# A change to a kernel

A Trainium2 kernel in Tile for eight cores. Each change is traced through the code before it is run; then its result is given, and at the end why.

## The inputs

From the reference program:

~~~python
kernel_name = 'mk_seq_postln_d1_jaxref_r8_66d5f3'
~~~

The reference program's inputs, by name, type and shape, before any split over the cores:

~~~text
L0_attn_x: bfloat16 [2, 2048, 128]
L0_attn_ln_gamma: bfloat16 [128]
L0_attn_ln_beta: bfloat16 [128]
L0_attn_in_proj_w: bfloat16 [512, 128]
L0_attn_conv_w: bfloat16 [256, 1, 4]
L0_attn_conv_b: bfloat16 [256]
L0_attn_x_proj_w: bfloat16 [96, 256]
L0_attn_dt_proj_w: bfloat16 [256, 64]
L0_attn_dt_proj_b: bfloat16 [256]
L0_attn_A_log: bfloat16 [256, 16]
L0_attn_D: bfloat16 [256]
L0_attn_out_proj_w: bfloat16 [128, 256]
L0_ffn_Wg: bfloat16 [128, 8]
L0_ffn_bg: bfloat16 [8]
L0_ffn_W1: bfloat16 [8, 128, 512]
L0_ffn_b1: bfloat16 [8, 512]
L0_ffn_W2: bfloat16 [8, 512, 128]
L0_ffn_b2: bfloat16 [8, 128]
~~~

## The kernel

This version passes the check below.

~~~python
import numpy as np
import ml_dtypes
import concourse.bass as bass
import concourse.tile as tile
from concourse import mybir
F32 = mybir.dt.float32
BF = mybir.dt.bfloat16
HF = mybir.dt.float16
ACTF = mybir.ActivationFunctionType
ALU = mybir.AluOpType
ALL8 = [list(range(8))]
def input_shard_spec():
    return {"L0_attn_x": ("core_a", None, None)}
def _tables():
    un = np.zeros((128, 4, 2, 128))
    red = np.zeros((128, 4, 2, 128))
    for b in range(2):
        for c in range(4):
            for h in range(2):
                for a in range(16):
                    for nh in range(2):
                        src = b * 64 + c * 16 + a
                        dst = nh * 64 + b * 32 + h * 16 + a
                        un[src, c, h, dst] = 1
                        red[dst, c, h, src] = 1
    first = np.zeros((128, 512))
    first[:, 0:128] = np.eye(128)
    first[:, 128:256] = 2 * np.eye(128)
    first[:, 256:320] = np.vstack([np.eye(64), np.eye(64)])
    first[:, 384:512] = np.eye(128, k=-1)
    first[0, 384:511] -= 1
    bf = ml_dtypes.bfloat16
    return first.astype(bf), un.reshape(128, 1024).astype(bf), red.reshape(128, 1024).astype(bf)
def kernel(tc, ins, outs):
    nc = tc.nc
    I = {k.replace("L0_attn_", "").replace("L0_ffn_", "f_"): v for k, v in ins.items()}
    I = {k: v[tuple(slice(None) for _ in v.shape)] for k, v in I.items()}
    out = outs[0][:, :, :]
    first_np, un_np, red_np = _tables()
    t_first = nc.inline_tensor(first_np, name="t_first")
    t_un = nc.inline_tensor(un_np, name="t_un")
    t_red = nc.inline_tensor(red_np, name="t_red")
    t_mask = nc.inline_tensor(np.array([[0.0], [1.0], [1.0], [1.0]], np.float32), name="t_mask")
    pid = nc.sync.partition_id()
    c = pid % 4
    from contextlib import ExitStack
    with ExitStack() as st:
        W = st.enter_context(tc.tile_pool(name="w", bufs=1))
        S = st.enter_context(tc.tile_pool(name="s", bufs=1))
        R = st.enter_context(tc.tile_pool(name="r", bufs=2))
        D = st.enter_context(tc.tile_pool(name="dr", bufs=1, space=bass.MemoryType.DRAM))
        PA = st.enter_context(tc.tile_pool(name="pa", bufs=2, space=bass.MemoryType.PSUM))
        PB = st.enter_context(tc.tile_pool(name="pb", bufs=2, space=bass.MemoryType.PSUM))
        PC = st.enter_context(tc.tile_pool(name="pc", bufs=1, space=bass.MemoryType.PSUM))
        PD = st.enter_context(tc.tile_pool(name="pd", bufs=2, space=bass.MemoryType.PSUM))
        PE_ = st.enter_context(tc.tile_pool(name="pe", bufs=1, space=bass.MemoryType.PSUM))
        xt = S.tile([128, 4, 128], BF, name="xt")
        xh = S.tile([12, 128], BF, name="xh")
        tab = W.tile([128, 512], BF, name="tab")
        w1p = W.tile([128, 8, 512], HF, name="w1p")
        pre = W.tile([128, 2], F32, name="pre")
        eps6 = W.tile([128, 1], F32, name="eps6")
        identb, id2, redA, shift = tab[:, 0:128], tab[:, 128:256], tab[:, 256:384], tab[:, 384:512]
        win = W.tile([128, 2, 2, 128], BF, name="win")
        cw = W.tile([128, 2, 4], BF, name="cw")
        vec = W.tile([128, 8], BF, name="vec")
        xpw = W.tile([96, 256], BF, name="xpw")
        dtw = W.tile([128, 2, 64], BF, name="dtw")
        opw = W.tile([128, 256], BF, name="opw")
        alog = W.tile([128, 8], BF, name="alog")
        unw = W.tile([128, 8, 128], BF, name="unw")
        redw = W.tile([128, 8, 128], BF, name="redw")
        maskt = W.tile([128, 1], F32, name="maskt")
        w1 = W.tile([128, 8, 512], BF, name="w1")
        w2 = W.tile([128, 8, 4, 128], BF, name="w2")
        b2 = W.tile([128, 8, 128], BF, name="b2")
        wg = W.tile([128, 8], BF, name="wg")
        wgf = W.tile([128, 8], F32, name="wgf")
        warm = W.tile([128, 512], BF, name="warm")
        identh = W.tile([128, 128], HF, name="identh")
        identf = W.tile([128, 128], F32, name="identf")
        xperm = W.tile([96, 96], BF, name="xperm")
        vecf = W.tile([128, 8], F32, name="vecf")
        ones_b = W.tile([128, 128], BF, name="ones_b")
        nhalf = W.tile([128, 8], F32, name="nhalf")
        dg = W.tile([128, 8, 128], BF, name="dg")
        wz = W.tile([128, 2, 128], HF, name="wz")
        xpt = W.tile([128, 2, 96], BF, name="xpt")
        dtt = W.tile([64, 2, 128], BF, name="dtt")
        owt = W.tile([128, 2, 128], BF, name="owt")
        A = W.tile([128, 8], F32, name="A")
        st6 = S.tile([128, 5, 6], F32, name="st6")
        mv = S.tile([128, 5, 2], F32, name="mv")
        rstd = S.tile([128, 5], F32, name="rstd")
        hT = S.tile([128, 4, 131], HF, name="hT")
        uc = S.tile([128, 2, 4, 128], HF, name="uc")
        sz = S.tile([128, 2, 4, 128], BF, name="sz")
        xd = S.tile([96, 512], HF, name="xd")
        dd = S.tile([128, 4, 2, 2, 128], BF, name="dd")
        uD = S.tile([128, 2, 4, 128], BF, name="uD")
        NA = 3
        ab = [S.tile([128, 8, 514], F32, name=f"ab{i}") for i in range(NA)]
        dbb = [S.tile([128, 8, 514], BF, name=f"dbb{i}") for i in range(2)]
        hsb = [S.tile([128, 8, 514], BF, name=f"hsb{i}") for i in range(2)]
        bcb = [S.tile([128, 2, 8, 512], HF, name=f"bcb{i}") for i in range(2)]
        zt = ab[2][:, 0:2, 2:514]
        xn = bcb[1][:, 0, 0:2, :].rearrange("p j t -> p (j t)")[:, 0:640].rearrange("p (k t) -> p k t", k=5)
        wconv = bcb[1][:, 1, 0:2, :].rearrange("p h (k d) -> p h k d", k=4)
        rc = [S.tile([128, 2, 2, 128], BF, name=f"rc{k}") for k in range(4)]
        bcd = [D.tile([32, 8, 128], HF, name=f"bcd{k}") for k in range(4)]
        yr = [S.tile([128, 256], BF, name=f"yr{k}") for k in range(4)]
        ev = [D.tile([8, 128, 128], BF, name=f"ev{k}") for k in range(4)]
        x1e = S.tile([128, 4, 129], F32, name="x1e")
        x1 = x1e[:, :, 0:128]
        x1T = S.tile([128, 4, 128], HF, name="x1T")
        acc = S.tile([128, 4, 128], F32, name="acc")
        wgt = S.tile([128, 4, 8], F32, name="wgt")
        fo = S.tile([128, 4, 128], BF, name="fo")
        shared = [t[:] for t in rc + bcd + yr + ev]
        EN = mybir.EngineType
        with tc.collective(replica_groups=ALL8, shared_outs=shared, sems=16) as cc, tc.manual_schedule(
            engines={EN.Pool, EN.DVE, EN.Activation, EN.PE, EN.SP}
        ):
            sm = cc.sems
            x = I["x"]
            ap = bass.AP
            nc.scalar.dma_start(out=cw[:], in_=I["conv_w"].rearrange("(h p) o k -> p h (o k)", p=128))
            nc.scalar.dma_start(out=tab[:], in_=t_first[:, :])
            nc.scalar.dma_start(out=win[:].rearrange("p q h m -> p (q h) m"), in_=I["in_proj_w"].rearrange("(g p) m -> p g m", p=128))
            v0 = x[0, bass.ds(c * 128, 128), :]
            nc.sync.dma_start(
                out=xt[:], in_=ap(v0.tensor, v0.offset, [[128, 128], [512 * 128, 4], [1, 128]], runtime_checks=v0.runtime_checks)
            )
            vh = x[0, bass.ds(c * 128 + 509, 3), :]
            nc.sync.dma_start(
                out=xh[3:12, :], in_=ap(vh.tensor, vh.offset, [[512 * 128, 3], [128, 3], [1, 128]], runtime_checks=vh.runtime_checks)
            )
            nc.sync.dma_start(out=xh[0:3, :], in_=x[0, bass.ds((c * 128 + 2045) % 2048, 3), :])
            nc.scalar.dma_start(out=xpw[:], in_=I["x_proj_w"][:, :])
            nc.scalar.dma_start(out=dtw[:], in_=I["dt_proj_w"].rearrange("(h p) m -> p h m", p=128))
            for i, nm in enumerate(["ln_gamma", "ln_beta"]):
                nc.gpsimd.dma_start(out=vec[:, i : i + 1], in_=I[nm].unsqueeze(1))
            for i, nm in enumerate(["conv_b", "dt_proj_b", "D"]):
                nc.gpsimd.dma_start(out=vec[:, 2 + 2 * i : 4 + 2 * i], in_=I[nm].rearrange("(h p) -> p h", p=128))
            nc.sync.dma_start(out=maskt[:], in_=t_mask[bass.ds(c, 1), :].to_broadcast([128, 1]))
            w2v = I["f_W2"].rearrange("e (q h) d -> h e q d", h=128)
            nc.sync.dma_start(out=unw[:].rearrange("p a b -> p (a b)"), in_=t_un[:, :])
            nc.sync.dma_start(out=w1[:], in_=I["f_W1"].rearrange("e d h -> d e h"))
            nc.sync.dma_start(out=w2[:, 0:4], in_=w2v[:, 0:4])
            for nh in range(2):
                for b in range(2):
                    va = I["A_log"][bass.ds(pid * 16, 16), nh * 8 : nh * 8 + 8]
                    nc.sync.dma_start(
                        out=alog[nh * 64 + b * 32 : nh * 64 + b * 32 + 32, :],
                        in_=ap(va.tensor, va.offset, [[128 * 16, 2], [16, 16], [1, 8]], runtime_checks=va.runtime_checks),
                    )
            nc.scalar.dma_start(out=opw[:], in_=I["out_proj_w"][:, :])
            nc.vector.memset(warm[:], 0.0)
            scr = [PD.tile([128, 512], F32, name="pd")[:]]
            def keep(n):
                for _ in range(n):
                    nc.tensor.matmul(scr[0], warm[:, 0:128], warm[:, 0 : scr[0].shape[-1]], start=scr[0].shape[-1] == 512, stop=scr[0].shape[-1] == 512, skip_group_check=True)
            keep(10)
            nc.gpsimd.memset(nhalf[:], -0.5)
            nc.gpsimd.memset(eps6[:], 1e-6)
            nc.scalar.activation(pre[:, 0:1], warm[:, 0:1], ACTF.Sqrt)
            nc.gpsimd.tensor_copy(vecf[:], vec[:])
            for t in ab:
                nc.gpsimd.memset(t[:, :, 0:2], 0.0)
            for t in dbb:
                nc.gpsimd.memset(t[:, :, 0:2], 0.0)
            nc.gpsimd.memset(ones_b[:], 1.0)
            nc.gpsimd.memset(x1e[:, :, 128:129], 1.0)
            nc.gpsimd.memset(b2[:], 0.0)
            nc.gpsimd.dma_start(out=w1p[127:128], in_=I["f_b1"].unsqueeze(0))
            nc.gpsimd.dma_start(out=wgf[127:128], in_=I["f_bg"].unsqueeze(0))
            nc.vector.tensor_copy(identh[:], identb)
            nc.vector.tensor_copy(identf[:], identb)
            nc.vector.tensor_copy(xperm[:, 0:64], identb[0:96, 0:64])
            nc.vector.tensor_copy(
                xperm[:, 64:96].rearrange("p (n q j) -> p n q j", n=2, q=2),
                identb[0:96, 64:96].rearrange("p (q n j) -> p n q j", n=2, q=2),
            )
            nc.vector.memset(mv[:, 4, :], 1.0)
            nc.vector.tensor_tensor(
                out=dg[:],
                in0=identb.unsqueeze(1).to_broadcast([128, 8, 128]),
                in1=cw[:].rearrange("p h k -> p (h k)").unsqueeze(2).to_broadcast([128, 8, 128]),
                op=ALU.mult,
            )
            for h in range(2):
                ps = PA.tile([128, 4, 128], F32, name="ps")
                nc.tensor.matmul(ps[:], win[:, 0, h, :], dg[:, 4 * h : 4 * h + 4, :], start=True, stop=True)
                if h == 0:
                    nc.scalar.copy(wconv[:, h], ps[:])
            pw_ = PC.tile([128, 4, 128], F32, name="py")
            for h in range(2):
                nc.tensor.matmul(pw_[:, h, :], win[:, 1, h, :], identb, start=True, stop=True)
            for k in range(4):
                nc.vector.bn_stats(st6[:, k, :], xt[:, k, :])
            nc.vector.bn_stats(st6[0:12, 4, :], xh[:])
            for k in range(4):
                nc.vector.bn_aggr(mv[:, k, :], st6[:, k, :])
            nc.vector.bn_aggr(mv[0:12, 4, :], st6[0:12, 4, :])
            nc.scalar.activation(rstd[:], mv[:, :, 1], ACTF.Sqrt, bias=eps6[:, 0:1])
            nc.scalar.copy(wconv[:, 1], ps[:])
            nc.vector.tensor_copy(wz[:], pw_[:, 0:2, :])
            nc.vector.reciprocal(rstd[:], rstd[:])
            pe1 = PE_.tile([128, 4, 128], F32, name="pe")
            for h in range(2):
                nc.tensor.matmul(pe1[:, h, 0:96], xpw[:, h * 128 : h * 128 + 128], xperm[0:96, 0:96], start=True, stop=True)
                nc.tensor.matmul(pe1[0:64, 2 + h, :], dtw[:, h, :], identb, start=True, stop=True)
            for h in range(2):
                nc.tensor.matmul(pw_[:, 2 + h, :], opw[:, h * 128 : h * 128 + 128], identb, start=True, stop=True)
            nc.scalar.copy(xpt[:], pe1[:, 0:2, 0:96])
            nc.scalar.copy(dtt[:], pe1[0:64, 2:4, :])
            nc.scalar.activation(pre[:, 1:2], warm[:, 0:1], ACTF.Silu)
            keep(4)
            for k in range(4):
                nc.vector.tensor_scalar(xn[:, k, :], xt[:, k, :], mv[:, k, 0:1], rstd[:, k : k + 1], ALU.subtract, ALU.mult)
            nc.vector.tensor_scalar(xn[0:12, 4, :], xh[:], mv[0:12, 4, 0:1], rstd[0:12, 4:5], ALU.subtract, ALU.mult)
            nc.vector.tensor_scalar_mul(owt[:], pw_[:, 2:4, :], 0.5)
            ps = PD.tile([128, 4, 128], F32, name="pd")
            for k in range(4):
                nc.tensor.matmul(ps[:, k, :], xn[:, k, :], identh[:], start=True, stop=True)
            ps2 = PE_.tile([128, 512], F32, name="pe")
            nc.tensor.matmul(ps2[:, 0:12], xn[0:12, 4, :], identh[0:12, 0:12], start=True, stop=True)
            keep(4)
            nc.vector.tensor_scalar(hT[:, 0:2, 3:131], ps[:, 0:2], vecf[:, 0:1], vecf[:, 1:2], ALU.mult, ALU.add)
            nc.scalar.activation(hT[:, 2:4, 3:131], ps[:, 2:4], ACTF.Identity, bias=vecf[:, 1:2], scale=vecf[:, 0:1])
            nc.vector.tensor_scalar(
                hT[:, :, 0:3], ps2[:, 0:12].rearrange("p (k t) -> p k t", k=4), vecf[:, 0:1], vecf[:, 1:2], ALU.mult, ALU.add
            )
            nc.vector.tensor_scalar_mul(hT[:, 0, 0:3], hT[:, 0, 0:3], maskt[:, 0:1])
            pz = [PC.tile([128, 512], F32, name="py"), PE_.tile([128, 512], F32, name="pe")]
            px = PD.tile([128, 512], F32, name="pd")
            n0 = n1 = 0
            def send_bc(k):
                return cc.remote_dma_broadcast_einops(
                    bcd[k][:], xd[64:96, k * 128 : k * 128 + 128], remote_sem=sm[k], repeat="R n t -> S n R t"
                )
            def send_rc(k):
                return cc.remote_dma_broadcast_einops(
                    rc[k][:].rearrange("p a b d -> p (a b d)"),
                    dd[:, k].rearrange("p a b d -> p (a b d)"),
                    remote_sem=sm[4 + k],
                    rearrange="R (S a) f -> S (R a) f",
                    sizes={"a": 16},
                )
            for h in range(2):
                nc.tensor.matmul(pz[h][:], wz[:, h, :], hT[:, :, 3:131], start=True, stop=True)
                nc.scalar.activation(zt[:, h], pz[h][:], ACTF.Tanh, scale=0.5)
                nc.vector.scalar_tensor_tensor(
                    sz[:, h].rearrange("p k t -> p (k t)"), zt[:, h], 1.0, pz[h][:], ALU.add, ALU.mult
                )
            pcv = [PA.tile([128, 4, 128], F32, name="ps") for _ in range(2)]
            for i in range(2):
                for h in range(2):
                    for kk in range(4):
                        nc.tensor.matmul(
                            pcv[i][:, 2 * h : 2 * h + 2],
                            wconv[:, h, kk, :],
                            hT[:, 2 * i : 2 * i + 2, kk : kk + 128],
                            start=(kk == 0),
                            stop=(kk == 3),
                        )
            for i in range(2):
                for h in range(2):
                    nc.scalar.activation(uc[:, h, 2 * i : 2 * i + 2], pcv[i][:, 2 * h : 2 * h + 2], ACTF.Silu, bias=vecf[:, 2 + h : 3 + h])
                for h in range(2):
                    nc.tensor.matmul(px[0:96, i * 256 : i * 256 + 256], xpt[:, h, :], uc[:, h, 2 * i : 2 * i + 2], start=(h == 0), stop=(h == 1))
                if i == 0:
                    nc.vector.tensor_copy(xd[64:96, 0:128], px[64:96, 0:128])
                    n0 = send_bc(0)
                nc.vector.tensor_copy(xd[0:64, i * 256 : i * 256 + 256], px[0:64, i * 256 : i * 256 + 256])
            nc.vector.tensor_copy(xd[64:96, 128:512], px[64:96, 128:512])
            for i in range(2):
                ps = PA.tile([128, 4, 128], F32, name="ps")
                for h in range(2):
                    nc.tensor.matmul(ps[:, 2 * h : 2 * h + 2], dtt[:, h, :], xd[0:64, i * 256 : i * 256 + 256], start=True, stop=True)
                for h in range(2):
                    nc.scalar.activation(dd[:, 2 * i : 2 * i + 2, 0, h, :], ps[:, 2 * h : 2 * h + 2], ACTF.Softplus, bias=vecf[:, 4 + h : 5 + h])
                nc.vector.tensor_tensor(
                    out=dd[:, 2 * i : 2 * i + 2, 1, :, :],
                    in0=dd[:, 2 * i : 2 * i + 2, 0, :, :],
                    in1=uc[:, :, 2 * i : 2 * i + 2, :].rearrange("p h k t -> p k h t"),
                    op=ALU.mult,
                )
                for k in (2 * i, 2 * i + 1):
                    n1 = send_rc(k)
                if i == 0:
                    for k in range(1, 4):
                        send_bc(k)
            for k in range(4):
                cc.wait_inc(sm[k], n0, acquire=[bcd[k][:]])
                cc.wait_inc(sm[4 + k], n1, acquire=[rc[k][:]])
            for h in range(2):
                nc.vector.tensor_scalar_mul(uD[:, h], uc[:, h], vecf[:, 6 + h : 7 + h])
            nc.vector.tensor_tensor(out=uD[:], in0=uD[:], in1=sz[:], op=ALU.mult)
            scr[0] = PD.tile([128, 512], F32, name="pd")[:]
            keep(7)
            nc.scalar.activation(A[:], alog[:], ACTF.Exp)
            nc.vector.tensor_scalar_mul(A[:], A[:], -1.0)
            def load_moe():
                nc.sync.dma_start(out=b2[0:1], in_=I["f_b2"].unsqueeze(0))
                nc.sync.dma_start(out=wg[:], in_=I["f_Wg"][:, :])
            def shift_w1(e):
                p = PA.tile([128, 512], F32, name="ps")
                nc.tensor.matmul(p[:], shift, w1[:, e, :], start=True, stop=True)
                nc.scalar.copy(w1p[0:127, e, :], p[0:127])
            def load_bc(k, q, lo=0, hi=8):
                bc = bcb[k % 2]
                for nh in range(2):
                    for b in range(2):
                        p0 = nh * 64 + b * 32
                        src = bcd[k][q * 8 + nh * 16 + lo : q * 8 + nh * 16 + hi, 4 * b : 4 * b + 4, :]
                        src = src.rearrange("n c t -> n (c t)").unsqueeze(0).to_broadcast([32, hi - lo, 512])
                        nc.sync.dma_start(out=bc[p0 : p0 + 32, q, lo:hi], in_=src)
            pdl = {}
            dut = {}
            pdu = {}
            def unperm_u(k):
                pdu[k] = PA.tile([128, 512], F32, name="ps")
                unperm_(k, 1, pdu[k])
                dut[k] = R.tile([128, 512], BF, name="du", bufs=4)
                nc.scalar.copy(dut[k][:], pdu[k][:])
            def unperm_d(k):
                pdl[k] = PB.tile([128, 512], F32, name="pb")
                unperm_(k, 0, pdl[k])
            def unperm_(k, q, pp):
                for c4 in range(4):
                    for h in range(2):
                        nc.tensor.matmul(
                            pp[:, c4 * 128 : c4 * 128 + 128], unw[:, c4 * 2 + h, :], rc[k][:, q, h, :], start=(h == 0), stop=(h == 1)
                        )
            def exp_(n):
                k, j = divmod(n, 8)
                nc.scalar.activation(ab[k % NA][:, j, 2:514], pdl[k][:], ACTF.Exp, scale=A[:, j : j + 1])
            def db(p, eng):
                k, q = divmod(p, 4)
                eng.tensor_tensor(
                    out=dbb[k % 2][:, 2 * q : 2 * q + 2, 2:514],
                    in0=dut[k][:].unsqueeze(1).to_broadcast([128, 2, 512]),
                    in1=bcb[k % 2][:, 0, 2 * q : 2 * q + 2],
                    op=ALU.mult,
                )
            def db1(j):
                nc.vector.tensor_tensor(out=dbb[0][:, j, 2:514], in0=dut[0][:], in1=bcb[0][:, 0, j], op=ALU.mult)
            def col(p):
                k, q = divmod(p, 4)
                if k:
                    f = nc.vector.tensor_copy if k == 1 else nc.scalar.copy
                    f(dbb[k % 2][:, 2 * q : 2 * q + 2, 1:2], hsb[(k - 1) % 2][:, 2 * q : 2 * q + 2, 513:514])
            def scan(n):
                k, j = divmod(n, 8)
                nc.vector.tensor_tensor_scan(hsb[k % 2][:, j], ab[k % NA][:, j], dbb[k % 2][:, j], 0.0, ALU.mult, ALU.add)
            def hc2(n):
                k, j = divmod(n, 8)
                nc.vector.tensor_tensor(
                    out=dbb[k % 2][:, j : j + 2, 2:514], in0=hsb[k % 2][:, j : j + 2, 2:514], in1=bcb[k % 2][:, 1, j : j + 2], op=ALU.mult
                )
            def hcs(ms):
                ms = list(ms)
                while ms:
                    if len(ms) > 1 and ms[1] == ms[0] + 1:
                        hc2(ms[0])
                        ms = ms[2:]
                    else:
                        hc(ms.pop(0), nc.vector)
            def hc(n, eng):
                k, j = divmod(n, 8)
                eng.tensor_tensor(out=dbb[k % 2][:, j, 2:514], in0=hsb[k % 2][:, j, 2:514], in1=bcb[k % 2][:, 1, j], op=ALU.mult)
            py = {}
            cnt = {}
            def red(n):
                k, j = divmod(n, 8)
                i = cnt.get(k, 0)
                cnt[k] = i + 1
                if n >= 29:
                    for h in range(2):
                        for c4 in range(4):
                            nc.tensor.matmul(
                                py[k][:, h * 128 : h * 128 + 128],
                                redw[:, c4 * 2 + h, :],
                                dbb[k % 2][:, j, 2 + c4 * 128 : 2 + c4 * 128 + 128],
                                start=False,
                                stop=(n == 31 and c4 == 3 and h == 1),
                                skip_group_check=True,
                            )
                    if n == 31:
                        ycopy(k, py[k])
                    return
                last = 7 if k < 3 else 4
                if i == 0:
                    py[k] = PC.tile([128, 512], F32, name="py")
                p = py[k]
                nc.tensor.matmul(p[:], redA, dbb[k % 2][:, j, 2:514], start=(i == 0), stop=(i == last))
                if i == last:
                    ya = R.tile([128, 512], BF, name="ya")
                    nc.scalar.copy(ya[:], p[:])
                    py[k] = ya
            def ycopy(k, p):
                ys = R.tile([128, 256], BF, name="ys")
                nc.scalar.copy(ys[:], p[:, 0:256])
                py[k] = ys
            def red2(k):
                p = PA.tile([128, 512], F32, name="ps") if k < 3 else PC.tile([128, 512], F32, name="py")
                for h in range(2):
                    for c4 in range(4):
                        nc.tensor.matmul(
                            p[:, h * 128 : h * 128 + 128],
                            redw[:, c4 * 2 + h, :],
                            py[k][:, c4 * 128 : c4 * 128 + 128],
                            start=(c4 == 0 and h == 0),
                            stop=(k < 3 and c4 == 3 and h == 1),
                            skip_group_check=True,
                        )
                if k == 3:
                    py[k] = p
                    return
                ycopy(k, p)
            def ysend(k):
                n = cc.remote_dma_broadcast_einops(yr[k][:], py[k][:], remote_sem=sm[8 + k], rearrange="R (S a) f -> S (R a) f", sizes={"a": 16})
                cc.wait_inc(sm[8 + k], n, acquire=[yr[k][:]])
            s3 = {}
            ygs = {}
            def s3a(k):
                yg = R.tile([128, 2, 128], BF, name="yg")
                nc.vector.tensor_tensor(out=yg[:], in0=yr[k][:].rearrange("p (h t) -> p h t", h=2), in1=sz[:, :, k, :], op=ALU.mult)
                ygs[k] = yg
            def s3a_pre(k):
                po = PE_.tile([128, 512], F32, name="pe")
                po = po[:, 0:128]
                nc.tensor.matmul(po, id2, xt[:, k, :], start=True, stop=False)
                for h in range(2):
                    nc.tensor.matmul(po, uD[:, h, k, :], owt[:, h, :], start=False, stop=False)
                s3[k] = po
            def s3a_pe(k):
                po, yg = s3[k], ygs[k]
                for h in range(2):
                    nc.tensor.matmul(po, yg[:, h, :], owt[:, h, :], start=False, stop=(h == 1))
                s3[k] = po
            def ln_stats(src):
                s6 = R.tile([128, 6], F32, name="s6")
                m2 = R.tile([128, 2], F32, name="m2")
                nc.vector.bn_stats(s6[:], src)
                nc.vector.bn_aggr(m2[:], s6[:])
                rs = R.tile([128, 1], F32, name="rs")
                nc.vector.tensor_scalar_add(rs[:], m2[:, 1:2], 1e-5)
                nc.gpsimd.tensor_tensor(out=rs[:], in0=rs[:], in1=nhalf[:, 0:1], op=ALU.pow)
                return m2, rs
            def s3b(k):
                s3[k] = (s3[k],) + ln_stats(s3[k])
            def s3c(k):
                po, m2, rs = s3[k]
                nc.vector.tensor_scalar(x1[:, k, :], po, m2[:, 0:1], rs[:, 0:1], ALU.subtract, ALU.mult)
            def s3c_pe(k):
                pt = PE_.tile([128, 512], F32, name="pe")[:, 0:128]
                nc.tensor.transpose(pt, x1e[:, k, 1:129], identf[:])
                x1Tf = R.tile([128, 128], F32, name="x1Tf")
                nc.scalar.copy(x1T[:, k, :], pt)
                nc.scalar.copy(x1Tf[:], pt)
                s3[k] = x1Tf
            def s3c_lg(k):
                x1Tf = s3[k]
                pg = PE_.tile([128, 512], F32, name="pe")
                nc.tensor.matmul(pg[:, 0:8], x1Tf[:], wgf[:], start=True, stop=True)
                s3[k] = pg
            def s3d(k):
                pg = s3[k]
                m8 = R.tile([128, 8], F32, name="m8")
                nc.vector.max(m8[:], pg[:, 0:8])
                nm = R.tile([128, 1], F32, name="nm")
                nc.vector.tensor_scalar_mul(nm[:], m8[:, 0:1], -0.5)
                s3[k] = (pg, m8, nm)
            def s3d_a(k):
                pg, m8, nm = s3[k]
                th = R.tile([128, 8], F32, name="th")
                nc.scalar.activation(th[:], pg[:, 0:8], ACTF.Tanh, bias=nm[:, 0:1], scale=0.5)
                lg = R.tile([128, 8], F32, name="lg")
                nc.scalar.copy(lg[:], pg[:, 0:8])
                pg = lg
                s3[k] = (pg, m8, th)
            def s3e(k):
                pg, m8, th = s3[k]
                dn = R.tile([128, 8], F32, name="dn")
                V = nc.vector
                ops = [
                    lambda: V.tensor_scalar(dn[:], th[:], -1.0, 1.0, ALU.mult, ALU.add),
                    lambda: V.reciprocal(dn[:], dn[:]),
                    lambda: V.scalar_tensor_tensor(ex[:], th[:], 1.0, dn[:], ALU.add, ALU.mult, accum_out=su[:]),
                    lambda: V.reciprocal(su[:], su[:]),
                    lambda: V.scalar_tensor_tensor(ex[:], pg[:, 0:8], m8[:, 1:2], ex[:], ALU.is_ge, ALU.mult),
                    lambda: V.tensor_scalar_mul(wgt[:, k, :], ex[:], su[:, 0:1]),
                ]
                ex = R.tile([128, 8], F32, name="ex")
                su = R.tile([128, 1], F32, name="su")
                drips.extend(ops)
            drips = []
            def drip():
                if drips:
                    drips.pop(0)()
            gts = {}
            pos = {}
            def moe1(k, e):
                moe1_pe(k, e)
                gelu(k, e)
            phs = {}
            def moe1_pe(k, e):
                ph = PA.tile([128, 4, 128], F32, name="ps")
                for q in range(4):
                    nc.tensor.matmul(ph[:, q, :], w1p[:, e, q * 128 : q * 128 + 128], x1T[:, k, :], start=True, stop=True)
                phs[k, e] = ph
            def gelu(k, e):
                ph = phs.pop((k, e))
                g = R.tile([128, 4, 128], BF, name="g", bufs=6)
                nc.scalar.activation(g[:], ph[:], ACTF.Gelu)
                gts[k, e] = g
            banks = []
            accp = []
            scaled = {}
            used = [0]
            owner = {}
            def moe2(k, e):
                if not banks:
                    banks.extend([PD.tile([128, 512], F32, name="pd"), PD.tile([128, 512], F32, name="pd"), PB.tile([128, 512], F32, name="pb")])
                i = used[0] % len(banks)
                if owner.get(i) in pos:
                    moe_dve(*owner[i])
                owner[i] = (k, e)
                po = banks[i][:, 0:128]
                used[0] += 1
                nc.tensor.matmul(po, ones_b[:], b2[:, e, :], start=True, stop=False)
                for q in range(4):
                    nc.tensor.matmul(po, gts[k, e][:, q, :], w2[:, e, q, :], start=False, stop=(q == 3))
                pos[k, e] = po
            def moe_pe(k, e):
                if e < 8:
                    moe1(k, e)
                if e >= 1:
                    moe2(k, e - 1)
            def moe_dve(k, e):
                if (k, e) not in pos:
                    return
                if on_act(k, e):
                    sc = R.tile([128, 128], HF, name="sc", bufs=4)
                    nc.scalar.activation(sc[:], pos.pop((k, e)), ACTF.Identity, scale=wgt[:, k, e : e + 1])
                    scaled[k, e] = sc
                    return
                src = x1[:, k, :] if e == 0 or (k, e) == (1, 4) else acc[:, k, :]
                nc.vector.scalar_tensor_tensor(
                    acc[:, k, :], pos.pop((k, e)), wgt[:, k, e : e + 1], src, ALU.mult, ALU.add
                )
            def on_act(k, e):
                return k == 0 or (k == 1 and e < 4)
            def moe_acc(k, e):
                o = accp[0][:, k * 128 : k * 128 + 128]
                nc.tensor.matmul(o, identh[:], scaled[k, e][:], start=(e == 0), stop=(k == 1 and e == 3), skip_group_check=True)
                if k == 0 and e == 7:
                    nc.tensor.matmul(o, identf[:], x1[:, k, :], start=False, stop=True, skip_group_check=True)
            def facc(k):
                return accp[0][:, k * 128 : k * 128 + 128] if k < 1 else acc[:, k, :]
            def fin_a(k):
                V = nc.vector
                s6 = R.tile([128, 6], F32, name="s6")
                m2 = R.tile([128, 2], F32, name="m2")
                rs = R.tile([128, 1], F32, name="rs")
                def last():
                    V.tensor_scalar_add(rs[:], m2[:, 1:2], 1e-5)
                    nc.gpsimd.tensor_tensor(out=rs[:], in0=rs[:], in1=nhalf[:, 0:1], op=ALU.pow)
                ops = [lambda: V.bn_stats(s6[:], facc(k)), lambda: V.bn_aggr(m2[:], s6[:]), last]
                if k == 1:
                    ops.insert(0, lambda: V.tensor_tensor(out=acc[:, 1, :], in0=acc[:, 1, :], in1=accp[0][:, 128:256], op=ALU.add))
                fins.extend(ops)
                s3[k] = (m2, rs)
            fins = []
            ov = out.rearrange("b (k c p) d -> k b c (p d)", k=4, c=4, p=128)
            def fin_b(k):
                m2, rs = s3[k]
                nc.vector.tensor_scalar(fo[:, k, :], facc(k), m2[:, 0:1], rs[:, 0:1], ALU.subtract, ALU.mult)
            def fin_c(k):
                n = cc.remote_dma_broadcast_einops(ev[k][:], fo[:, k, :], remote_sem=sm[12 + k], repeat="R p f -> S R p f")
                cc.wait_inc(sm[12 + k], n, acquire=[ev[k][:]])
                nc.sync.dma_start(out=ov[k], in_=ev[k][:].rearrange("(b c) p f -> b c (p f)", b=2))
            load_bc(0, 0, 0, 2)
            load_bc(0, 0, 2, 4)
            load_bc(0, 0, 4, 8)
            load_bc(0, 1, 0, 4)
            load_bc(0, 1, 4, 8)
            load_bc(1, 0)
            nc.sync.dma_start(out=redw[:].rearrange("p a b -> p (a b)"), in_=t_red[:, :])
            load_bc(1, 1)
            unperm_u(0)
            unperm_d(0)
            db1(0)
            for n in range(8):
                exp_(n)
                if n == 3:
                    unperm_u(1)
                    unperm_d(1)
            for n in range(8, 16):
                exp_(n)
                if n == 9:
                    unperm_u(2)
                    unperm_d(2)
            for n in range(16, 24):
                exp_(n)
                if n == 17:
                    unperm_u(3)
            load_moe()
            for p in range(1, 4):
                db(p, nc.gpsimd)
            slots = {}
            pslots = {}
            mslots = {}
            def put(n, f, *a):
                slots.setdefault(n, []).append((f, a))
            def putp(n, f, *a):
                pslots.setdefault(n, []).append((f, a))
            for k in range(3):
                putp((12, 20, 27)[k], s3a_pre, k)
            for k, tt in ((0, (13, 14, 15, 17, 18, 18, 19, 19, 20)), (1, (20, 21, 22, 23, 24, 24, 25, 25, 26)), (2, (28, 29, 30, 99, 99, 99, 99, 99, 99))):
                for f, p_, n in zip((s3a, s3a_pe, s3b, s3c, s3c_pe, s3c_lg, s3d, s3d_a, s3e), (0, 1, 0, 0, 1, 1, 0, 1, 0), tt):
                    (putp if p_ else put)(n, f, k)
            seq = [(k, e) for k in range(4) for e in range(8)]
            mcount = {19: 1, 20: 1, 21: 1, 22: 2, 23: 1, 24: 2, 25: 1, 26: 2, 27: 2, 28: 1}
            aslots = {}
            cslots = {}
            i = 0
            for n in sorted(mcount):
                for _ in range(mcount[n]):
                    mslots.setdefault(n, []).append(i)
                    if i >= 2 and on_act(*seq[i - 2]):
                        at = max(n + 1, 23 + 5 * seq[i - 2][0])
                        aslots.setdefault(at, []).append(seq[i - 2])
                        cslots.setdefault(at + 1, []).append(seq[i - 2])
                    i += 1
            def moe_pos(i):
                if i < 32:
                    moe1(*seq[i])
                if i >= 2:
                    moe2(*seq[i - 2])
            on_pool = {1, 8, 16, 20, 24, 25, 26, 27, 28, 30}
            pool_q = []
            dve_q = []
            red_q = []
            for n in range(32):
                k, j = divmod(n, 8)
                for m in [m for m in pool_q if m <= n - 1]:
                    hc(m, nc.gpsimd)
                    pool_q.remove(m)
                if n % 2 == 0 and 4 <= n // 2 + 3 < 16:
                    db(n // 2 + 3, nc.gpsimd)
                if n == 10:
                    unperm_d(3)
                if n % 2 and 4 <= (n + 1) // 2 < 8:
                    col((n + 1) // 2)
                scan(n)
                if n % 2 and 8 <= (n + 5) // 2 < 16:
                    col((n + 5) // 2)
                if n == 0:
                    db1(1)
                    load_bc(2, 0)
                for fs in ((s3d, s3d_a), (s3e,)):
                    for f, a_ in slots.get(n, []) + pslots.get(n, []):
                        if f in fs:
                            f(*a_)
                drip()
                if n == 30:
                    hc(30, nc.gpsimd)
                else:
                    (pool_q if n in on_pool else dve_q).append(n)
                red_q.append(n)
                if j == 7:
                    hcs(dve_q)
                    dve_q = []
                for m in [m for m in red_q if m not in dve_q and m <= n - 3 - (m in on_pool) * (3 if n < 24 else 1) or (n == 30 and m < 29) or (n == 31 and m < 30)]:
                    if m == 29:
                        red2(3)
                    red(m)
                    red_q.remove(m)
                if 10 <= n < 18:
                    exp_(n + 14)
                    shift_w1(n - 10)
                if n == 16:
                    pw = PA.tile([128, 512], F32, name="ps")
                    nc.tensor.matmul(pw[:, 0:8], shift, wg[:], start=True, stop=True)
                    nc.scalar.copy(wgf[0:127], pw[0:127, 0:8])
                if n < 15:
                    keep(2)
                elif n == 15:
                    accp.append(PB.tile([128, 512], F32, name="pb"))
                    nc.tensor.matmul(accp[0][:], warm[:, 0:128], warm[:], start=True, stop=True, skip_group_check=True)
                    scr[0] = accp[0][:, 256:512]
                for f, a_ in pslots.get(n, ()):
                    if f in (s3a_pre, s3a_pe, s3c_pe):
                        f(*a_)
                for k_, e in cslots.get(n, ()):
                    moe_acc(k_, e)
                for k_, e in aslots.get(n, ()):
                    moe_dve(k_, e)
                lgs = [a_ for f, a_ in pslots.get(n, ()) if f is s3c_lg]
                for i in mslots.get(n, ()):
                    moe_pos(i)
                    if lgs:
                        s3c_lg(*lgs.pop())
                for a_ in lgs:
                    s3c_lg(*a_)
                if j == 0 and k >= 1:
                    for m in [m for m in red_q if m < n]:
                        red(m)
                        red_q.remove(m)
                if j == 1 and k >= 1:
                    red2(k - 1)
                for f, a_ in pslots.get(n, ()):
                    if f not in (s3d_a, s3a_pre, s3a_pe, s3c_pe, s3c_lg):
                        f(*a_)
                for f, a_ in slots.get(n, ()):
                    if f not in (s3d, s3e):
                        f(*a_)
                if 15 <= n < 26:
                    keep(2)
                drip()
                lag = 2 if n < 6 else 1
                ms = [m for m in dve_q if m <= n - lag]
                if ms and (len(ms) > 1 or ms[0] + 1 in on_pool or ms[0] <= n - 3 or n >= 29):
                    hcs(ms)
                    dve_q = [m for m in dve_q if m not in ms]
                drip()
                if j == 2 and k >= 1:
                    ysend(k - 1)
                if n == 10:
                    load_bc(2, 1)
                    load_bc(3, 0)
                if n in (13, 15):
                    e = n - 9
                    nc.sync.dma_start(out=w2[:, e : e + 2], in_=w2v[:, e : e + 2])
                if j == 7 and k == 1:
                    load_bc(3, 1)
            s3c(2)
            for m in red_q:
                red(m)
            ysend(3)
            s3c_pe(2)
            fin_a(0)
            while fins:
                fins.pop(0)()
            banks.append(PC.tile([128, 512], F32, name="py"))
            for q in (32, 33):
                for k, e in cslots.get(q, ()):
                    moe_acc(k, e)
                for k, e in aslots.get(q, ()):
                    moe_dve(k, e)
            def m1(i):
                if i < 32:
                    moe1(*seq[i])
            def m2_(i):
                moe2(*seq[i - 2])
            def ms(i):
                if not on_act(*seq[i - 2]):
                    moe_dve(*seq[i - 2])
            def pos_(i):
                m1(i)
                m2_(i)
                ms(i)
            def mix(a_):
                n = min(len(fins), len(drips))
                while drips or fins:
                    if drips:
                        drips.pop(0)()
                    if fins:
                        fins.pop(0)()
            def m1p(i):
                moe1_pe(*seq[i])
            def m1g(i):
                gelu(*seq[i])
            def dr(a_):
                q = drips or fins
                if q:
                    q.pop(0)()
            tail = [
                (m1, 14), (m2_, 14), (s3c_lg, 2), (ms, 14), (m1, 15), (s3d, 2), (m2_, 15), (s3d_a, 2), (ms, 15),
                (m1, 16), (s3a, 3), (s3e, 2), (dr, 0), (m2_, 16), (s3a_pre, 3), (dr, 0), (dr, 0),
                (m1, 17), (s3a_pe, 3), (ms, 16), (dr, 0), (dr, 0), (s3b, 3), (dr, 0), (m2_, 17), (ms, 17),
                (m1, 18), (m2_, 18), (s3c, 3), (ms, 18), (fin_b, 0), (fin_c, 0), (fin_a, 1), (dr, 0),
                (m1, 19), (m2_, 19), (ms, 19), (dr, 0),
                (m1, 20), (s3c_pe, 3), (m2_, 20), (ms, 20), (dr, 0),
                (m1p, 21), (s3c_lg, 3), (m1g, 21), (m2_, 21), (s3d, 3), (dr, 0), (ms, 21),
                (s3d_a, 3), (m1, 22), (m2_, 22), (s3e, 3), (dr, 0), (ms, 22), (dr, 0), (fin_b, 1), (fin_c, 1), (dr, 0),
                (m1, 23), (m2_, 23), (ms, 23), (dr, 0), (m1, 24), (m2_, 24), (dr, 0), (ms, 24), (dr, 0),
                (pos_, 25), (fin_a, 2), (dr, 0), (pos_, 26), (dr, 0),
                (pos_, 27), (dr, 0),
                (pos_, 28), (pos_, 29), (fin_b, 2), (fin_c, 2),
                (pos_, 30), (pos_, 31), (pos_, 32), (pos_, 33),
                (fin_a, 3), (mix, 0), (fin_b, 3), (fin_c, 3),
            ]
            for f, a_ in tail:
                f(a_)
~~~

## The check

Each version is built for the chip and then run in the instruction-level simulator with its race detector on. The run must end, and the outputs must be finite and agree with the reference within bounds. A version can fail by a data race, a semaphore race, a deadlock, NaN or inf, wrong values, a read of memory that it has not written, or a refusal by the build. The simulator fills memory that was never written with NaN and refuses most reads of bytes that still belong to an earlier tile. Tile gives a tile its slot at its first write; tiles of one tag take their slots in the order in which the code first writes them, while other ready work may be reordered; a deadlock over slots is found when the kernel is built.

## Change 1, to the kernel above

~~~diff
--- before.py
+++ after.py
@@ -73,7 +73,7 @@
         maskt = W.tile([128, 1], F32, name="maskt")
         w1 = W.tile([128, 8, 512], BF, name="w1")
         w2 = W.tile([128, 8, 4, 128], BF, name="w2")
-        b2 = W.tile([128, 8, 128], BF, name="b2")
+        b2 = W.tile([8, 128], BF, name="b2")
         wg = W.tile([128, 8], BF, name="wg")
         wgf = W.tile([128, 8], F32, name="wgf")
         warm = W.tile([128, 512], BF, name="warm")
@@ -81,7 +81,6 @@
         identf = W.tile([128, 128], F32, name="identf")
         xperm = W.tile([96, 96], BF, name="xperm")
         vecf = W.tile([128, 8], F32, name="vecf")
-        ones_b = W.tile([128, 128], BF, name="ones_b")
         nhalf = W.tile([128, 8], F32, name="nhalf")
         dg = W.tile([128, 8, 128], BF, name="dg")
         wz = W.tile([128, 2, 128], HF, name="wz")
@@ -115,6 +114,8 @@
         x1T = S.tile([128, 4, 128], HF, name="x1T")
         acc = S.tile([128, 4, 128], F32, name="acc")
         wgt = S.tile([128, 4, 8], F32, name="wgt")
+        wgh = S.tile([128, 4, 8], HF, name="wgh")
+        wTh = S.tile([8, 4, 128], HF, name="wTh")
         fo = S.tile([128, 4, 128], BF, name="fo")
         shared = [t[:] for t in rc + bcd + yr + ev]
         EN = mybir.EngineType
@@ -169,9 +170,7 @@
                 nc.gpsimd.memset(t[:, :, 0:2], 0.0)
             for t in dbb:
                 nc.gpsimd.memset(t[:, :, 0:2], 0.0)
-            nc.gpsimd.memset(ones_b[:], 1.0)
             nc.gpsimd.memset(x1e[:, :, 128:129], 1.0)
-            nc.gpsimd.memset(b2[:], 0.0)
             nc.gpsimd.dma_start(out=w1p[127:128], in_=I["f_b1"].unsqueeze(0))
             nc.gpsimd.dma_start(out=wgf[127:128], in_=I["f_bg"].unsqueeze(0))
             nc.vector.tensor_copy(identh[:], identb)
@@ -302,7 +301,7 @@
             nc.scalar.activation(A[:], alog[:], ACTF.Exp)
             nc.vector.tensor_scalar_mul(A[:], A[:], -1.0)
             def load_moe():
-                nc.sync.dma_start(out=b2[0:1], in_=I["f_b2"].unsqueeze(0))
+                nc.sync.dma_start(out=b2[:], in_=I["f_b2"][:, :])
                 nc.sync.dma_start(out=wg[:], in_=I["f_Wg"][:, :])
             def shift_w1(e):
                 p = PA.tile([128, 512], F32, name="ps")
@@ -492,6 +491,7 @@
                     lambda: V.reciprocal(su[:], su[:]),
                     lambda: V.scalar_tensor_tensor(ex[:], pg[:, 0:8], m8[:, 1:2], ex[:], ALU.is_ge, ALU.mult),
                     lambda: V.tensor_scalar_mul(wgt[:, k, :], ex[:], su[:, 0:1]),
+                    lambda: nc.gpsimd.tensor_copy(wgh[:, k, :], wgt[:, k, :]),
                 ]
                 ex = R.tile([128, 8], F32, name="ex")
                 su = R.tile([128, 1], F32, name="su")
@@ -530,9 +530,8 @@
                 owner[i] = (k, e)
                 po = banks[i][:, 0:128]
                 used[0] += 1
-                nc.tensor.matmul(po, ones_b[:], b2[:, e, :], start=True, stop=False)
                 for q in range(4):
-                    nc.tensor.matmul(po, gts[k, e][:, q, :], w2[:, e, q, :], start=False, stop=(q == 3))
+                    nc.tensor.matmul(po, gts[k, e][:, q, :], w2[:, e, q, :], start=(q == 0), stop=(q == 3))
                 pos[k, e] = po
             def moe_pe(k, e):
                 if e < 8:
@@ -558,6 +557,20 @@
                 nc.tensor.matmul(o, identh[:], scaled[k, e][:], start=(e == 0), stop=(k == 1 and e == 3), skip_group_check=True)
                 if k == 0 and e == 7:
                     nc.tensor.matmul(o, identf[:], x1[:, k, :], start=False, stop=True, skip_group_check=True)
+            pb2 = {}
+            def bias_t(k):
+                pt = accp[0][0:8, 384:512]
+                nc.tensor.matmul(pt, wgh[:, k, :], identh[:], start=True, stop=True, skip_group_check=True)
+                (nc.scalar.copy if k < 2 else nc.vector.tensor_copy)(wTh[:, k, :], pt)
+                pb2[k] = accp[0][:, 256:384]
+            def bias_mm(k):
+                if k < 2:
+                    o = accp[0][:, k * 128 : k * 128 + 128]
+                    nc.tensor.matmul(o, wTh[:, k, :], b2[:], start=False, stop=False, skip_group_check=True)
+                else:
+                    nc.tensor.matmul(pb2[k], wTh[:, k, :], b2[:], start=True, stop=True, skip_group_check=True)
+            def bias_add(k):
+                nc.vector.tensor_tensor(out=acc[:, k, :], in0=acc[:, k, :], in1=pb2[k], op=ALU.add)
             def facc(k):
                 return accp[0][:, k * 128 : k * 128 + 128] if k < 1 else acc[:, k, :]
             def fin_a(k):
@@ -691,14 +704,18 @@
                 elif n == 15:
                     accp.append(PB.tile([128, 512], F32, name="pb"))
                     nc.tensor.matmul(accp[0][:], warm[:, 0:128], warm[:], start=True, stop=True, skip_group_check=True)
-                    scr[0] = accp[0][:, 256:512]
+                    scr[0] = accp[0][:, 256:384]
                 for f, a_ in pslots.get(n, ()):
                     if f in (s3a_pre, s3a_pe, s3c_pe):
                         f(*a_)
                 for k_, e in cslots.get(n, ()):
                     moe_acc(k_, e)
+                    if e == 0:
+                        bias_mm(k_)
                 for k_, e in aslots.get(n, ()):
                     moe_dve(k_, e)
+                if n in (22, 27):
+                    bias_t(n // 27)
                 lgs = [a_ for f, a_ in pslots.get(n, ()) if f is s3c_lg]
                 for i in mslots.get(n, ()):
                     moe_pos(i)
@@ -782,15 +799,15 @@
                 (m1, 14), (m2_, 14), (s3c_lg, 2), (ms, 14), (m1, 15), (s3d, 2), (m2_, 15), (s3d_a, 2), (ms, 15),
                 (m1, 16), (s3a, 3), (s3e, 2), (dr, 0), (m2_, 16), (s3a_pre, 3), (dr, 0), (dr, 0),
                 (m1, 17), (s3a_pe, 3), (ms, 16), (dr, 0), (dr, 0), (s3b, 3), (dr, 0), (m2_, 17), (ms, 17),
-                (m1, 18), (m2_, 18), (s3c, 3), (ms, 18), (fin_b, 0), (fin_c, 0), (fin_a, 1), (dr, 0),
+                (m1, 18), (bias_t, 2), (m2_, 18), (bias_mm, 2), (s3c, 3), (ms, 18), (fin_b, 0), (fin_c, 0), (fin_a, 1), (dr, 0),
                 (m1, 19), (m2_, 19), (ms, 19), (dr, 0),
                 (m1, 20), (s3c_pe, 3), (m2_, 20), (ms, 20), (dr, 0),
                 (m1p, 21), (s3c_lg, 3), (m1g, 21), (m2_, 21), (s3d, 3), (dr, 0), (ms, 21),
                 (s3d_a, 3), (m1, 22), (m2_, 22), (s3e, 3), (dr, 0), (ms, 22), (dr, 0), (fin_b, 1), (fin_c, 1), (dr, 0),
                 (m1, 23), (m2_, 23), (ms, 23), (dr, 0), (m1, 24), (m2_, 24), (dr, 0), (ms, 24), (dr, 0),
-                (pos_, 25), (fin_a, 2), (dr, 0), (pos_, 26), (dr, 0),
+                (pos_, 25),(bias_add, 2), (fin_a, 2), (dr, 0), (pos_, 26), (dr, 0),
                 (pos_, 27), (dr, 0),
-                (pos_, 28), (pos_, 29), (fin_b, 2), (fin_c, 2),
+                (pos_, 28), (bias_t, 3), (pos_, 29), (bias_mm, 3), (bias_add, 3), (fin_b, 2), (fin_c, 2),
                 (pos_, 30), (pos_, 31), (pos_, 32), (pos_, 33),
                 (fin_a, 3), (mix, 0), (fin_b, 3), (fin_c, 3),
             ]
~~~

### Trace

1. Hunks in order.
 - `b2` shrinks from [128,8,128] to [8,128] BF; `ones_b` and both memsets go; `load_moe` fills all of `b2`.
 - `wgh` [128,4,8] HF and `wTh` [8,4,128] HF are new in pool S.
 - `s3e` gains a seventh drip: a Pool copy of `wgt[:, k, :]` into `wgh[:, k, :]`.
 - `moe2` drops the bias matmul; `start=(q == 0)`.
 - `bias_t`, `bias_mm`, `bias_add` are new; for k = 2 and 3 they use columns 256:384 and 384:512 of the `accp[0]` bank.
 - `scr[0]` narrows to columns 256:384.
 - The loop calls `bias_mm(k_)` after `moe_acc(k_, 0)`, and `bias_t(n // 27)` at n = 22 and 27.
 - The tail gains `bias_t`, `bias_mm`, `bias_add` for k = 2 and 3, but no `dr`.

2. Shapes and operands. `bias_t` has stationary [128,8] and moving `identh` [128,128], both HF, with output [8,128] at PSUM partitions 0..7. `bias_mm` contracts over 8 partitions: `wTh` [8,128] against `b2` [8,128], output [128,128]. Neither exceeds 512 fp32 columns. The Pool copy stays in SBUF, as the Trainium skill's PSUM page requires of GpSimd. The HF/BF mixture has a neighbour in `xpt` against `uc`. Space shrinks on balance. Nothing is illegal here.

3. Removed lines. Do readers of `ones_b` or of the old `b2[:, e, :]` remain? The only reader was the deleted matmul in `moe2`. Its start moves to q = 0, so each 128-column group still begins with a clear and ends at q = 3. Reading `b2` as [8,128] follows a DMA that fills all eight partitions. This closes.

4. `keep` after the narrowing. `scr[0].shape[-1]` is 128, hence not 512, so start is False; zeros from `warm` are added in columns 256:384. That area was set to zero by the 512-column matmul at n = 15. `bias_mm(2)` later uses start=True there. No stale value enters.

5. Is `wgh[:, 0, :]` written before `bias_t(0)`? `s3e` for k = 0 sits at slot 20, and the `fs` loop calls it before that trip's first `drip()`. Each trip has three unconditional `drip()` calls: after the `fs` loop, after the late `keep(2)`, and after `hcs(ms)`. So n = 20 issues ops 1 to 3 and n = 21 issues ops 4 to 6. The first drip of n = 22 issues op 7, the Pool copy. `bias_t` stands later in that trip. The read follows the write, and Tile orders them across engines.

6. Same question for k = 1. The tuple is `(20, 21, 22, 23, 24, 24, 25, 25, 26)`, so `s3e(1)` is at n = 26, where ops 1 to 3 go out. At n = 27 the first drip issues op 4, the second `reciprocal`. Then `if n in (22, 27): bias_t(n // 27)` runs with k = 1 and reads `wgh[:, 1, :]`. Ops 5 and 6 come later in that trip; op 7, the only writer of `wgh[:, 1, :]`, comes at the first drip of n = 28. No memset covers `wgh`, and k = 0 wrote only its own 8 columns. Tile takes dependencies from code order, so it treats the later copy as a write after this read. The read meets bytes no instruction has written: a certain fault.

7. Bits of the bank at that same call. `moe_acc` trips follow from `mcount`: (0,0) to (0,2) at n = 24, (0,3) at 25, (0,4) and (0,5) at 26, (0,6) at 27, (0,7) at 28. `bias_t(1)` has start=True on partitions 0..7 of the same bank. By the skill's PSUM page that clears the written bits over the whole 2 KiB bank in quadrant 0. So (0,7) would overwrite columns 0:128 on partitions 0..31 and lose experts 0 to 6 and the bias. A second fault, of the wrong-value kind, met after the one in step 6. The call at n = 22 precedes (0,0) and does no such harm; `moe_acc(1,0)` with its own start comes at n = 29, after (0,7).

8. Tail, k = 2. `s3e(2)` appends 7 ops. The `dr` entries before `bias_t(2)` are one directly after it, two after `s3a_pre`, two after `(ms, 16)`, one after `s3b`: six. `wgt[:, 2, :]` is ready for `(ms, 18)`, but the seventh op is popped only at the `dr` after `fin_a(1)`. So `bias_t(2)` also reads unwritten `wgh[:, 2, :]`.

9. Does the extra op upset `fins`? `dr` takes `drips or fins`. `fin_a(1)` queues four ops: add, bn_stats, bn_aggr, `last`. The next `dr` is spent on the seventh drip of k = 2. The ones after `(ms, 19)`, `(ms, 20)` and `(s3d, 3)` take add, bn_stats, bn_aggr. Then `s3e(3)` fills `drips`, so the two following `dr` take drips, and `fin_b(1)` reads `rs` before `last` has written it. Without the seventh op, `last` fitted exactly. This is another read of a tile with no prior write, and this one has not even received a slot, so the build itself may object to it.

10. k = 3. After `s3e(3)` come `dr` calls 1 to 3 around `(ms, 22)` and `fin_b(1)`, 4 after `(ms, 23)`, 5 and 6 around `(ms, 24)`, 7 after `(fin_a, 2)`. `bias_t(3)` follows `(pos_, 28)`, so `wgh[:, 3, :]` is written by then. But `bias_add(3)` updates `acc[:, 3, :]` right after `pos_(29)`. `seq[24]` is (3,0), processed at position 26, so `acc` already has (3,0) to (3,3) by then. That order closes.

11. Weighing. Three reads precede their writers on every schedule: `wgh` slices 1 and 2, and `rs` in `fin_b(1)`. The bits clear of step 7 would give finite wrong values, but is met later and behind poisoned data. The memory is NaN-filled, so the symptom could be reported as a NaN on the way; the cause met first is a read of never-written bytes. Forecast: the version is expected to fail by such a read.

Verdict before the run: it reads memory that it has not written, or goes out of bounds (chance of passing: 3 in 100).

### Result

The version read memory that it had not written, or went out of bounds.

~~~text
concourse.bass_interp.WorkerFailure: Worker process crashed during simulation: 1 (exit code 1), 2 (exit code 1), 3 (exit code 1), 4 (exit code 1), 5 (exit code 1), 6 (exit code 1), 7 (exit code 1), 8 (exit code 1)
Worker 1 raised RuntimeError: Attempt to read data for sbuf tensor wgh_193 (id: 69) accessed memory that's uninitialized
(The other workers' errors are in this exception's `raised`, and on stderr.)
~~~

## Trying a fix

Steps 6 and 8 found this. Worker 1 names `wgh_193`, the `wgh` tile. `bias_t(1)` at n = 27 precedes the seventh drip, as `bias_t(2)` does in the tail. Steps 7 and 9 join the repair. Step 10 missed that k = 3's seventh drip likewise displaces `last` of `fin_a(2)`, needed by `fin_b(2)`.

~~~diff
--- before.py
+++ after.py
@@ -715,6 +715,6 @@
                 for k_, e in aslots.get(n, ()):
                     moe_dve(k_, e)
-                if n in (22, 27):
-                    bias_t(n // 27)
+                if n in (22, 28):
+                    bias_t(n // 28)
                 lgs = [a_ for f, a_ in pslots.get(n, ()) if f is s3c_lg]
                 for i in mslots.get(n, ()):
@@ -800,5 +800,5 @@
                 (m1, 16), (s3a, 3), (s3e, 2), (dr, 0), (m2_, 16), (s3a_pre, 3), (dr, 0), (dr, 0),
                 (m1, 17), (s3a_pe, 3), (ms, 16), (dr, 0), (dr, 0), (s3b, 3), (dr, 0), (m2_, 17), (ms, 17),
-                (m1, 18), (bias_t, 2), (m2_, 18), (bias_mm, 2), (s3c, 3), (ms, 18), (fin_b, 0), (fin_c, 0), (fin_a, 1), (dr, 0),
+                (dr, 0), (m1, 18), (bias_t, 2), (m2_, 18), (bias_mm, 2), (s3c, 3), (ms, 18), (fin_b, 0), (fin_c, 0), (fin_a, 1), (dr, 0),
                 (m1, 19), (m2_, 19), (ms, 19), (dr, 0),
                 (m1, 20), (s3c_pe, 3), (m2_, 20), (ms, 20), (dr, 0),
@@ -806,5 +806,5 @@
                 (s3d_a, 3), (m1, 22), (m2_, 22), (s3e, 3), (dr, 0), (ms, 22), (dr, 0), (fin_b, 1), (fin_c, 1), (dr, 0),
                 (m1, 23), (m2_, 23), (ms, 23), (dr, 0), (m1, 24), (m2_, 24), (dr, 0), (ms, 24), (dr, 0),
-                (pos_, 25),(bias_add, 2), (fin_a, 2), (dr, 0), (pos_, 26), (dr, 0),
+                (dr, 0), (pos_, 25),(bias_add, 2), (fin_a, 2), (dr, 0), (pos_, 26), (dr, 0),
                 (pos_, 27), (dr, 0),
                 (pos_, 28), (bias_t, 3), (pos_, 29), (bias_mm, 3), (bias_add, 3), (fin_b, 2), (fin_c, 2),
~~~

At n = 28 the first drip writes `wgh[:, 1, :]`, `moe_acc(0, 7)` closes its sums, and only then `bias_t(1)` clears bits; `moe_acc(1, 0)` starts at n = 29. Each added `dr` takes one seventh drip, so all four ops of `fin_a(1)` and all three of `fin_a(2)` precede their `fin_b`. No tile or space is added. The remaining risk is a hidden fault in the new bias matmuls or their sharing of `accp[0]`; it looks small. Chance of passing: 89 in 100.

The patched version passed the check.

The run confirms the three hunks together; none was tested alone, and the patched version was not run on a chip. The patch cures the fault: the seventh op precedes every `bias_t`, and both `fin_a` queues drain before their `fin_b`. It keeps all that the change set out to do and adds only two pops and a one-trip delay of `bias_t(1)`. The code shows no other place to mend.

## Why change 1 failed

By the code and the run, dependencies follow traced order: a read traced before its only writer is not held for it. Before the change there was no `wgh`, and six queued ops matched the tail's pops exactly, so each `last` was issued in time.

A chip would be harmed too: TensorE would transpose leftover bytes, and `bias_mm(1)` would add them, weighted by `b2`, into the result.

The trace in hindsight. The forecast was right, by the true cause. Step 6 decided it; its drip count recounts correctly.

Step 11 is false in "Three reads precede their writers": `fin_b(2)` is another. After `fin_a(2)` the three remaining `dr` take the seventh drip of k = 3, the `last` of k = 1 and `bn_stats` of k = 2, so its `m2` and `rs` are unwritten.

Step 9's doubt that "the build itself may object" is settled: the run reached the simulator.

Step 7's clearing of the written bits is real by the PSUM page, but its harm was not shown by a run. The patched version still clears the bits but escapes the harm: at n = 28 `moe_acc(0, 7)` precedes `bias_t(1)`. It also lacks the faults of steps 8 and 9.

To carry over. When an op is appended to a queue drained by a fixed number of pops, recount the pops before every reader of its result, and before every later user of a queue that shares those pops.
